# A change to a kernel

A Trainium2 kernel in raw Bass. Each change is traced through the code before it is run; then its result is given, and at the end why.

## The inputs

From the reference program:

~~~python
kernel_name = 'mk_flamingo_gated_d1_seqx_r4_28e059'
~~~

The reference program's inputs, by name, type and shape:

~~~text
x: float32 [16, 256, 512]
ctx_2048: float32 [16, 256, 512]
g_xattn: float32 [1]
g_ffn: float32 [1]
L0_xattn_time_decay: float32 [512]
L0_xattn_time_first: float32 [512]
L0_ffn_router: float32 [512, 8]
L0_ffn_w_up_gate: float32 [8, 512, 704]
L0_ffn_w_down: float32 [8, 352, 512]
L0_ffn_shared_w_up_gate: float32 [512, 2816]
L0_ffn_shared_w_down: float32 [1408, 512]
~~~

## The kernel

This version passes the check below. Parts that the changes do not touch are left out, as marked.

~~~python
from collections import namedtuple
from contextlib import ExitStack
import concourse.bass as bass
from concourse import mybir
F32, F16, U32 = mybir.dt.float32, mybir.dt.float16, mybir.dt.uint32
ALU, ACT, AX = mybir.AluOpType, mybir.ActivationFunctionType, mybir.AxisListType
P = 128
BATCH, STEPS, D = 16, 256, 512
KT = D // P
TILES = BATCH * STEPS // P
UNITS = BATCH
UT = STEPS // P
UN = UT * P
# ... lines 14 to 24 left out
JT = J // P
# ... lines 26 to 33 left out
FIRST_HELD = UNITS - HELD
HTILES = HELD * UT
SP_N = 3
LOOP = (1, 6)
STAGE_AT = {
    "stats_x": (-21, -16),
    "norm_k": (-19, -13),
    "turn_k": (-18, -12),
    "factors": (-16, -10),
    "turn_v": (-16, -10),
    "den": (-14, -9),
    "num": (-13, -8),
    "divide": (-12, -7),
    "turn_y": (-11, -6),
    "add_y": (-10, -5),
    "norm_x2": (-9, -4),
    "split_x": (-8, -3),
# ... lines 51 to 60 stand in the diff
            (1, 5): [9], (1, 7): [10]}
W_LOAD_AT = {(-2, 6): [4, 5], (-2, 9): [6, 7], (-1, 1): [8], (-1, 2): [9, 10]}
D_LOAD_AT = {(0, 3): range(0, 4), (0, 4): range(4, 8), (0, 5): range(8, JT)}
class Unit(namedtuple("Unit", "n i")):
    @property
    def v(self):
        return 2 * self.n + self.i
    @property
    def par(self):
        return self.i % 2
    @property
    def half(self):
        return self.n + self.i // 2
    @property
    def fixed(self):
        return isinstance(self.n, int)
    def shift(self, d):
        return Unit(self.n, self.i + d)
    def exists(self):
        return not self.fixed or 0 <= self.v < UNITS
    def tile(self, k):
        return UT * self.v + k
# ... lines 83 to 91 left out
LAST = [Route(GROUPS - 1, 14 * (GROUPS - 1), TILES - GT, UT), Route(GROUPS, 14 * (GROUPS - 1) + 12, TILES - UT, UT)]
# ... lines 93 to 97 left out
def build(nc, x, ctx_in, g_x, g_f, t_decay, t_first, router, w_ug, w_dn, s_ug, s_dn, out):
    es = ExitStack()
    with es:
# ... lines 101 to 104 left out
        def sem(name):
            return es.enter_context(nc.semaphore(name))
# ... lines 107 to 117 left out
        sU = wreg[:, 0:JT * 2048].rearrange("p (m g h k c) -> p m g h k c", m=JT, g=2, h=2, k=KT)
        sD = wreg[:, JT * 2048:JT * 3072].rearrange("p (j h c) -> p j h c", j=JT, h=2)
        hh = hreg[:, :].rearrange("p (u j h t) -> p u j h t", u=3, j=JT, h=2)
        ust = ([acc[:, (16 + 2 * m) * D:(18 + 2 * m) * D] for m in range(8)] +
               [hreg[:, HW + 2048 * r:HW + 2048 * (r + 1)].bitcast(F32) for r in range(2)] + [wsp[:, 0:1024]])
        ust = [t.rearrange("p (g k c) -> p g k c", g=2, k=KT) for t in ust]
# ... lines 124 to 166 left out
        assert fr[0] <= FIRST_HELD * UT * D
# ... lines 168 to 207 left out
        sp_waits = sem("sp_waits"); dve_waits = sem("dve_waits"); pool_waits = sem("pool_waits"); act_waits = sem("act_waits")
        tab_in = sem("tab_in"); tab_turned = sem("tab_turned")
        const_in = sem("const_in"); pmade = sem("pmade"); tabs = sem("tabs")
        exps = sem("exps"); consts = sem("consts"); rhi = sem("rhi"); rlo = sem("rlo")
        x_in = [[sem(f"x_in{p}{k}") for k in range(UT)] for p in range(2)]; v_in = [sem(f"v_in{r}") for r in range(2)]
        bn_done = [sem(f"bn{n}") for n in range(2)]; inv_done = [sem(f"inv{n}") for n in range(2)]
        k_norm = sem("k_norm"); k_turned = sem("k_turned"); v_turned = sem("v_turned"); v_used = sem("v_used")
        ek_ready = sem("ek_ready"); k2_ready = sem("k2_ready")
        d_used = sem("d_used"); scanned_d = sem("scanned_d"); summed_d = sem("summed_d"); nd_ready = sem("nd_ready")
        carried = sem("carried"); scanned = sem("scanned"); summed = sem("summed")
        rcp_done = sem("rcp_done"); y_done = sem("y_done"); y_turned = sem("y_turned"); x2_done = sem("x2_done")
        xln_ready = sem("xln_ready"); xhi_ready = sem("xhi_ready"); xlo_ready = sem("xlo_ready")
        xhl_stored = [sem(f"xhl_stored{r}") for r in range(2)]
        x_turned = [sem(f"x_turned{r}") for r in range(2)]
# ... lines 222 to 228 stand in the diff
        down_ready = sem("down_ready"); down_added = sem("down_added")
        rsteps = sem("rsteps"); pos_ready = sem("pos_ready"); diff_ready = sem("diff_ready"); wexp_ready = sem("wexp_ready")
        tr_steps = sem("tr_steps")
        slots_zeroed = sem("slots_zeroed"); zeros_made = sem("zeros_made"); slots_sent = sem("slots_sent")
        slots_back = sem("slots_back"); slots_turned = sem("slots_turned"); gidx_ready = sem("gidx_ready")
        eidx_ready = sem("eidx_ready")
        gathered = [sem(f"gathered{r}") for r in range(4)]
        xg_turned = [[sem(f"xg_turned{r}{t}") for t in range(2)] for r in range(2)]
        def pair_of(e, p):
            return e // 2 if isinstance(e, int) else (e - p) // 2
        def turn_done(e, p, j, t):
            q = EC * p + j
            return xg_turned[q % 2][t], 16 * (EC * pair_of(e, p) + q // 2 + 1)
        ew_in = [sem(f"ew_in{r}") for r in range(2)]
        ew_hi = sem("ew_hi"); ew_lo = sem("ew_lo")
        eup_ready = sem("eup_ready"); esilu_done = sem("esilu_done"); eh_ready = sem("eh_ready")
        ehhi_ready = sem("ehhi_ready"); ehlo_ready = sem("ehlo_ready")
        edown_ready = sem("edown_ready"); ostaged = sem("ostaged")
        rows_added = [sem(f"rows_added{r}") for r in range(2)]; stage_free = sem("stage_free"); moe_started = sem("moe_started")
        sums_in = sem("sums_in")
        combined = sem("combined"); out_stored = sem("out_stored")
# ... lines 250 to 264 left out
        def _(sp):
            def wait_alone(s, v):
                sp.wait_ge(s, v)
                sp.sem_inc(sp_waits, 1)
            def load_x(u, k):
                c = u.tile(k)
                sp.dma_start(acc_tile(c), x_rows[bass.ds(c * P, P), :]).then_inc(x_in[u.par][k], 16)
            def load_ctx(c, r):
                sp.dma_start(ctxb[r], ctx_rows[bass.ds(c * P, P), :]).then_inc(v_in[r], 16)
            def load_u(m):
                for g in range(2):
                    sp.dma_start(ust[m][:, g], ug_v[:, g, m]).then_inc(wu_in[m], 16)
            def load_d(j):
                sp.dma_start(dst[j], dn_v[:, j]).then_inc(wd_in[j], 16)
            def turn_and_store(u, k):
# ... lines 280 to 283 left out
                sp.dma_start_transpose(
                    xT[:, u.par, :, :, k * P:(k + 1) * P].rearrange("p h k t -> p (h k) t"), x16[k]).then_inc(x_turned[k], 16)
                sp.dma_start(xhl_d[bass.ds(c * P, P), :], x16[k]).then_inc(xhl_stored[k], 16)
            def start_sums(u):
                wait_alone(down_added, UT * u.v + UT)
                sp.dma_start(moe_d[bass.ds(u.v * UN, UN), :].rearrange("(j p) d -> p j d", p=P),
                             acc[:, bass.ds(u.v * UT * D, UT * D)].rearrange("p (j d) -> p j d", j=UT)).then_inc(moe_started, 16)
            def unit(u, first=0):
                for s in range(first, JT):
                    if s == 1 and not (u.fixed and not 2 <= u.v < FIRST_HELD + 2):
                        start_sums(u.shift(-2))
                    for v, k in tiles_at("turn_v", u, s):
                        if v.shift(1).exists():
                            wait_alone(v_turned, v.tile(k) + 1)
                            load_ctx(v.tile(k) + 2, k)
                    for m in W_LOAD_AT.get(key(u, s), ()):
                        load_u(m)
                    for v, k in tiles_at("split_x", u, s):
                        turn_and_store(v, k)
# ... lines 303 to 309 stand in the diff
                    if key(u, s) == (0, 7):
                        sp.wait_ge(pmade, PMADE)
                        sp.dma_start(moe_d[NTOK - HTILES * P:NTOK + 2 * P, :].rearrange("(p a) (b c) -> p (a b) c", p=P, c=P),
                                     zeros[:, :].unsqueeze(1).to_broadcast([P, (HTILES + 2) * KT, P])).then_inc(moe_started, 16)
            for k in range(UT):
                load_x(Unit(0, 0), k)
                load_ctx(k, k)
            load_u(0)
            for k in range(UT):
                load_x(Unit(0, 1), k)
            for m in range(1, 4):
                load_u(m)
            unit(Unit(0, -2), 1)
            for v in range(-1, 2):
                unit(Unit(0, v))
            with sp.Fori(*LOOP) as n:
                for i in range(2):
                    unit(Unit(n, i))
            for v in range(2 * LOOP[1], UNITS - 1):
                unit(Unit(0, v))
            def load_chunk(e, p, q):
                w = WCH * e + q
                r = (p + q) % 2
                if isinstance(e, int) and w < 2:
                    sp.wait_ge(xlo_ready, TILES)
                else:
                    wait_alone(ew_lo, w - 1)
                if q < 2 * KT:
                    k, g = q // 2, q % 2
                    src = w_ug[bass.ds(e, 1), k * P:(k + 1) * P, g * I:(g + 1) * I].rearrange("e k c -> (e k) c")
                    sp.dma_start(wst[r][:, 0:I], src).then_inc(ew_in[r], 16)
                else:
                    j = q - 2 * KT
                    src = w_dn[bass.ds(e, 1), j * P:j * P + IM[j], :].rearrange("e k c -> (e k) c")
                    sp.dma_start(wst[r][0:IM[j], :], src).then_inc(ew_in[r], 16)
            def turn_slots(e, p, j):
                cc = EC * e + j
                for t in range(2):
# ... lines 348 to 351 left out
                    sp.dma_start_transpose(
# ... lines 353 to 366 left out
            with sp.Fori(0, E // 2 - 1) as i:
# ... lines 368 to 371 left out
            for r in range(2):
                sp.wait_ge(rows_added[r], 16 * E * ET // 2)
            held = FIRST_HELD * UN
            sp.dma_start(sums, moe_d[held:NTOK, :].rearrange("(j p) d -> p j d", p=P)).then_inc(sums_in, 16)
            for lo in range(0, held, held // 2):
                sp.dma_start(out_rows[lo:lo + held // 2, :].rearrange("(p a) d -> p (a d)", p=P),
                             moe_d[lo:lo + held // 2, :].rearrange("(p a) d -> p (a d)", p=P)).then_inc(out_stored, 16)
            for c in range(FIRST_HELD * UT, TILES):
                sp.wait_ge(down_added, c + 1)
                sp.dma_start(out_rows[c * P:(c + 1) * P, :], acc[:, c * D:(c + 1) * D]).then_inc(out_stored, 16)
            sp.wait_ge(out_stored, 16 * (2 + HTILES))
            sp.wait_ge(moe_started, 16 * MOE_PARTS)
            for r in range(2):
                sp.wait_ge(xhl_stored[r], 16 * UNITS)
            sp.wait_ge(slots_sent, 16 * TOPK * TILES)
        @block.gpsimd
        def _(pool):
# ... lines 389 to 416 left out
            def inv_std(n, c):
                wait_alone(bn_done[n], 2 * c + 2)
                if not (isinstance(c, int) and c == 0):
                    wait_alone((k_norm, xhi_ready)[n], c)
                pool.tensor_scalar(ve[:, n:n + 1], mv[:, n, 1:2], EPS, None, ALU.add).then_inc(inv_done[n], 1)
                pool.wait_ge(inv_done[n], 3 * c + 1)
                pool.tensor_tensor(rstd[:, n:n + 1], ve[:, n:n + 1], mhalf[:, :], ALU.pow).then_inc(inv_done[n], 1)
                wait_alone(inv_done[n], 3 * c + 2)
                pool.tensor_scalar(nmr[:, n:n + 1], mv[:, n, 0:1], rstd[:, n:n + 1], -1.0, ALU.mult,
                                   ALU.mult).then_inc(inv_done[n], 1)
            def factors(c):
                first = isinstance(c, int) and c == 0
                if first:
                    pool.wait_ge(exps, 3)
                ekv = ek.rearrange("p (k t) -> p k t", k=KT)
                pool.wait_ge(ek_ready, c + 1)
                if not first:
                    pool.wait_ge(scanned, c)
                pool.tensor_tensor(scan_in[:, 1, :, 1:SEG], ekv, e12[:, 0, :].unsqueeze(2).to_broadcast([P, KT, P]),
                                   ALU.mult)
                if not first:
                    pool.wait_ge(y_done, c)
                pool.tensor_tensor(nd[:, 1], ekv, e12[:, 1, :].unsqueeze(2).to_broadcast([P, KT, P]),
                                   ALU.mult).then_inc(k2_ready, 1)
            def add_den(c):
                pool.wait_ge(d_used, c + 1)
                pool.wait_ge(scanned_d, c + 1)
                pool.tensor_tensor(nd[:, 1], nd[:, 1], scan_out[:, 1, :, 0:P], ALU.add).then_inc(summed_d, 1)
            def add_num(c):
                pool.wait_ge(scanned, c + 1)
                pool.tensor_tensor(nd[:, 0], nd[:, 0], scan_out[:, 0, :, 0:P], ALU.add).then_inc(summed, 1)
# ... lines 448 to 454 left out
            def split_up_lo(m):
                pool.wait_ge(wu_hi, m + 1)
                pool.tensor_tensor(sU[:, m, :, 1], ust[m], sU[:, m, :, 0], ALU.subtract).then_inc(wu_lo, 1)
            def split_down_lo(m):
                pool.wait_ge(wd_hi, m + 1)
                pool.tensor_tensor(sD[:, m, 1], dst[m], sD[:, m, 0], ALU.subtract).then_inc(wd_lo, 1)
            def hidden_lo(u, m):
# ... lines 462 to 464 left out
                pool.tensor_tensor(hh[:, u.par, m, 1, :], srng[:, r, :], hh[:, u.par, m, 0, :], ALU.subtract).then_inc(hlo_ready, 1)
            def unit(u, first=0):
                for s in range(first, JT):
# ... lines 468 to 471 left out
                    for v, k in tiles_at("factors", u, s):
                        factors(v.tile(k))
                    for v, k in tiles_at("den", u, s):
                        add_den(v.tile(k))
                    for v, k in tiles_at("num", u, s):
                        add_num(v.tile(k))
                    for v, k in tiles_at("add_y", u, s):
                        inv_std(1, v.tile(k))
                    for v, k in tiles_at("stats_x", u, s):
                        inv_std(0, v.tile(k))
                    for m in UP_LO_AT.get(key(u, s), ()):
                        split_up_lo(m)
                    for m in DN_LO_AT.get(key(u, s), ()):
                        split_down_lo(m)
                    if u.par == 0 and s > 7 and not (u.fixed and (u.v < 2 or u.v == UNITS - 2)):
                        for t in ((0,), (1,), (2, 3))[s - 8]:
                            send_slots(group_route(u.half - 1), t)
                    if u.fixed and u.v == UNITS - 3 and s == 10:
# ... lines 490 to 497 stand in the diff
                for i in range(2):
                    unit(Unit(n, i))
            for v in range(2 * LOOP[1], UNITS - 1):
                unit(Unit(0, v))
            for m in (JT - 2, JT - 1):
                hidden_lo(Unit(0, UNITS - 2), m)
            for r in LAST:
                for t in range(UT):
                    send_slots(r, t)
            pool.wait_ge(slots_sent, 16 * TOPK * TILES)
            pool.dma_start(tokt, slot_d[0:E * CAP, :].rearrange("(a b) o -> a b o", b=P)).then_inc(slots_back, 16)
            pool.wait_ge(gidx_ready, 3)
            for r in range(2):
                pool.wait_ge(xhl_stored[r], 16 * UNITS)
                pool.wait_ge(x_turned[r], 16 * UNITS)
# ... lines 513 to 553 left out
        def _(act):
# ... lines 555 to 572 left out
            def split_up_hi(m):
                act.wait_ge(wu_in[m], 32)
                act.activation(ust[m], ust[m], ACT.Copy, scale=WS).then_inc(wu_sc, 1)
                act.wait_ge(wu_sc, m + 1)
                act.activation(sU[:, m, :, 0], ust[m], ACT.Copy).then_inc(wu_hi, 1)
            def norm_k(c):
                if not (isinstance(c, int) and c == 0):
                    wait_alone(k_turned, c)
                wait_alone(inv_done[0], 3 * c + 3)
                act.activation(kbuf, acc_tile(c), ACT.Identity, bias=nmr[:, 0:1], scale=rstd[:, 0:1]).then_inc(k_norm, 1)
            def exp_k(c):
                act.wait_ge(k_turned, c + 1)
                if not (isinstance(c, int) and c == 0):
                    act.wait_ge(k2_ready, c)
                act.activation(ek, PT[:, :], ACT.Exp).then_inc(ek_ready, 1)
            def norm_x2(u, k):
                c = u.tile(k)
                if not (u.fixed and u.v == 0):
                    wait_alone(xlo_ready, c - 1)
                    wait_alone(xhl_stored[k], 16 * u.v)
                    wait_alone(x_turned[k], 16 * u.v)
                wait_alone(inv_done[1], 3 * c + 3)
                act.activation(xln[k], acc_tile(c), ACT.Identity, bias=nmr[:, 1:2], scale=rstd[:, 1:2]).then_inc(xln_ready, 1)
                act.activation(x16[k][:, 0:D], acc_tile(c), ACT.Identity, bias=nmr[:, 1:2],
                               scale=rstd[:, 1:2]).then_inc(xhi_ready, 1)
            def gate_factors():
                act.wait_ge(const_in, 16 * 3)
                act.activation(gates[:, 2:4], gates[:, 0:2], ACT.Tanh).then_inc(exps, 1)
                act.activation(rt_w[:, 0], rt_f[:, :, :], ACT.Copy, scale=WS).then_inc(rhi, 1)
# ... lines 602 to 604 left out
            def hidden_silu(u, m):
                n = JT * u.v + m
                r = m % SP_N
                act.wait_ge(up_ready, n + 1)
                free = ring_of(u, m)
                if free is not None:
                    act.wait_ge(hlo_ready, free)
                act.activation(srng[:, r, :], PU[r][:, 0:UN], ACT.Silu, scale=1.0 / WS).then_inc(silu_done, 1)
            def hidden_hi(u, m, buf):
                n = JT * u.v + m
                r = m % SP_N
                if m == 0:
# ... lines 617 to 623 stand in the diff
                        act.wait_ge(wd_lo, JT)
                        act.wait_ge(moe_started, 16 * MOE_PARTS)
                act.wait_ge(h_ready, n + 1)
                act.activation(hh[:, buf, m, 0, :], srng[:, r, :], ACT.Copy).then_inc(hhi_ready, 1)
            def buf_of(u):
                return 2 if u.fixed and u.v == UNITS - 1 else u.par
            def unit(u, first=0, also=None):
                for s in range(first, JT):
                    for v, k in tiles_at("norm_x2", u, s):
                        norm_x2(v, k)
                    for v, k in tiles_at("norm_k", u, s):
# ... lines 635 to 642 stand in the diff
                    elif u.par == 1 and s == 8 and not (u.fixed and u.v < 0):
                        exp_diff(group_route(u.half))
                    for m in UP_HI_AT.get(key(u, s), ()):
                        split_up_hi(m)
                    for m in DN_HI_AT.get(key(u, s), ()):
                        split_down_hi(m)
                    if not (u.fixed and u.v < 0):
                        if s > 0:
                            hidden_hi(u, s - 1, buf_of(u))
                        elif not (u.fixed and u.v == 0):
                            hidden_hi(u.shift(-1), JT - 1, u.shift(-1).par)
# ... lines 654 to 661 stand in the diff
                    unit(Unit(n, i))
            for v in range(2 * LOOP[1], UNITS - 1):
                unit(Unit(0, v))
            def weights_hi(e, p, q, half):
                r = (p + q) % 2
                act.wait_ge(ew_in[r], 16 * (WCH * half + (WCH * p + q) // 2 + 1))
                if q < 2 * KT:
                    act.activation(eU[p][:, q % 2, 0, q // 2], wst[r][:, 0:I], ACT.Copy, scale=WS).then_inc(ew_hi, 1)
                else:
                    j = q - 2 * KT
                    act.activation(eD[p][0:IM[j], j, 0], wst[r][0:IM[j], :], ACT.Copy, scale=WS).then_inc(ew_hi, 1)
            def expert_hidden(e, p, j, m):
# ... lines 674 to 700 left out
            unit(Unit(0, UNITS - 1), 0, lambda q: weights_hi(0, 0, q, 0))
            hidden_hi(Unit(0, UNITS - 1), JT - 1, 2)
# ... lines 703 to 710 left out
        def _(pe):
# ... lines 712 to 715 left out
            def turn_k(u, k):
                c = u.tile(k)
                pe.wait_ge(k_norm, c + 1)
                if not (u.fixed and u.v == 0):
                    pe.wait_ge(x2_done, c - 1)
                elif k == 1:
                    pe.wait_ge(ek_ready, 1)
                turn(PT, kbuf).then_inc(k_turned, 1)
            def turn_v(u, k):
                c = u.tile(k)
                if not (u.fixed and u.v == 0 and k == 0):
                    pe.wait_ge(v_used, c)
                else:
                    pe.wait_ge(exps, 3)
                pe.wait_ge(v_in[k], 16 * (u.v + 1))
                turn(PR, ctxb[k]).then_inc(v_turned, 1)
            def turn_y(u, k):
                c = u.tile(k)
                pe.wait_ge(y_done, c + 1)
                if u.fixed and u.v == UNITS - 1 and k == 1:
                    pe.wait_ge(x2_done, c)
                else:
                    pe.wait_ge(ek_ready, c + 2)
                turn(PT, nd[:, 0].rearrange("p k t -> p (k t)")).then_inc(y_turned, 1)
            def logits(u, k):
                c = u.tile(k)
                pe.wait_ge(x_turned[k], 16 * (u.v + 1))
                if isinstance(c, int) and c == 0:
                    pe.wait_ge(rlo, 1)
                else:
                    pe.wait_ge(logits_taken, c)
                if k == 1 and u.fixed and u.v == UNITS - 1:
                    pe.wait_ge(rsteps, LAST[0].base + LAST[0].pre + 1)
                elif k == 1 and u.par == 0 and not (u.fixed and u.v == 0):
                    r = group_route(u.half - 1)
                    pe.wait_ge(rsteps, r.base + r.pre + 1)
                for hl in range(2):
                    for kt in range(KT):
                        mm = pe.matmul(PL[:, 0:2 * E], xT[:, u.par, hl, kt, k * P:(k + 1) * P], rt_w[:, :, kt, :],
                                       start=(hl == 0 and kt == 0), stop=(hl == 1 and kt == KT - 1))
                mm.then_inc(logits_ready, 1)
            def positions(r, taken):
                pe.wait_ge(rsteps, r.base + r.pre)
                pe.wait_ge(logits_taken, taken)
                pe.matmul(PL[:, 0:r.nt * E], pref[:, 0, :], ohs[:, 0:r.nt, :], start=True, stop=False)
                pe.matmul(PL[:, 0:r.nt * E], pref[:, 1, :], ohx[:, 0:r.nt, :], start=False, stop=True).then_inc(pos_ready, 1)
            def up_pair(u, m, attend, attend_late):
                n = JT * u.v + m
                r = m % SP_N
                if m == 0:
# ... lines 766 to 772 stand in the diff
                done = 0
                for gu in range(2):
                    for kt in range(KT):
                        for a, b in ((0, 0), (0, 1), (1, 0)):
                            if done == 9:
                                attend()
                            if done == 18:
                                attend_late()
                            mm = pe.matmul(PU[r][:, gu * UN:(gu + 1) * UN], sU[:, m, gu, a, kt, :], xT[:, u.par, b, kt, :],
                                           start=(kt == 0 and a + b == 0), stop=(kt == KT - 1 and a == 1))
                            done += 1
                mm.then_inc(up_ready, 1)
            def turn_table():
                pe.wait_ge(slots_back, 16)
                pe.wait_ge(v_used, TILES)
                for n in range(2):
                    pe.transpose(PR[:, n * E * ET:(n + 1) * E * ET], tokt[:, :, n],
                                 ident[0:E * ET, 0:E * ET]).then_inc(slots_turned, 1)
            def down_block(u, j):
                if u.fixed and u.v == 0:
                    pe.wait_ge(wd_lo, j + 1)
                elif j == 0:
                    pe.wait_ge(down_added, UT * u.v)
                pe.wait_ge(hlo_ready, JT * u.v + j + 1)
                for t in range(UT):
# ... lines 798 to 802 left out
            def unit(u, first=0):
                for s in range(first, JT):
                    for v, k in tiles_at("turn_k", u, s):
                        turn_k(v, k)
                    def attend():
                        for v, k in tiles_at("turn_v", u, s):
                            turn_v(v, k)
                        for v, k in tiles_at("logits", u, s):
                            logits(v, k)
                        if u.fixed and u.v >= UNITS - 2:
                            if s == (7 if u.v == UNITS - 2 else 1):
                                positions(LAST[u.par], TILES - 1 + u.par)
                        elif u.par == 1 and s == 8 and not (u.fixed and u.v < 0):
                            positions(group_route(u.half), UT * u.v + 3)
# ... lines 817 to 829 stand in the diff
                            down_block(u.shift(-1), s)
# ... lines 831 to 838 stand in the diff
                    unit(Unit(n, i))
            for v in range(2 * LOOP[1], UNITS):
                unit(Unit(0, v))
            def up_chunk(e, p, j):
                cc = EC * e + j
                if j == 0:
                    pe.wait_ge(ew_lo, WCH * (e + 1))
                for t in range(2):
                    pe.wait_ge(*turn_done(e, p, j, t))
                for m in range(IT):
                    n = IT * cc + m
                    r = (p + j + m) % 2
# ... lines 851 to 853 left out
                    else:
                        pe.wait_ge(h_ready, JT * UNITS)
# ... lines 856 to 882 left out
            def held_down(u, t):
                PX = (PD, (PT, PR))[u % 2][t]
                if u == UNITS - 1:
                    pe.wait_ge(down_added, UT * (u - 2) + t + 1)
                buf = 2 if u == UNITS - 1 else u % 2
# ... lines 888 to 896 left out
            pe.wait_ge(down_added, FIRST_HELD * UT)
# ... lines 898 to 904 left out
            for u in range(FIRST_HELD + 1, UNITS):
                if u % 2 == 0:
                    pe.wait_ge(ostaged, ET * E)
                for t in range(UT):
                    held_down(u, t)
        @block.vector
        def _(dve):
# ... lines 912 to 914 left out
            def decay_table():
                dve.wait_ge(exps, 2)
                dve.tensor_copy(decay[:, :, 3:SEG], decay[:, :, 2].unsqueeze(2).to_broadcast([P, KT, SEG - 3])).then_inc(tabs, 1)
                dve.tensor_copy(decay[:, :, 1], decay[:, :, 2]).then_inc(tabs, 1)
                dve.memset(decay[:, :, 0], 0.0).then_inc(tabs, 1)
                dve.memset(lt[:, :], 0.0).then_inc(tabs, 1)
                dve.memset(topv[:, :], 0.0).then_inc(tabs, 1)
                dve.wait_ge(tabs, TABS - 1)
            def gate_table():
                dve.wait_ge(exps, 4)
                dve.tensor_scalar(gates[:, 0:1], gates[:, 3:4], 1.0 / (WS * HS), None, ALU.mult).then_inc(tabs, 1)
                dve.wait_ge(rhi, 1)
                dve.scalar_tensor_tensor(out=rt_w[:, 1], in0=rt_f[:, :, :], scalar=WS, in1=rt_w[:, 0],
                                         op0=ALU.mult, op1=ALU.subtract).then_inc(rlo, 1)
                dve.wait_ge(tabs, TABS)
# ... lines 930 to 938 left out
            def stats_x(u, k):
                wait_alone(x_in[u.par][k], 16 * (u.half + 1))
                stats(u.tile(k), 0)
            def den(u, k):
                c = u.tile(k)
                v = PR[:, :].rearrange("p (k t) -> p k t", k=KT)
                dve.wait_ge(k2_ready, c + 1)
                if k == 0:
                    dve.memset(scan_in[:, :, :, 0], 0.0).then_inc(carried, 1)
                    dve.memset(nd[:, 1, :, 0], 1.0).then_inc(nd_ready, 1)
                else:
                    dve.wait_ge(scanned, c)
                    dve.tensor_copy(scan_in[:, :, :, 0], scan_out[:, :, :, P]).then_inc(carried, 1)
                    dve.sem_inc(nd_ready, 1)
                dve.wait_ge(v_turned, c + 1)
                dve.wait_ge(nd_ready, c + 1)
                if not (u.fixed and u.v == 0 and k == 0):
                    dve.wait_ge(y_turned, c)
                dve.tensor_tensor(nd[:, 0], v, nd[:, 1], ALU.mult).then_inc(d_used, 1)
                dve.wait_ge(carried, c + 1)
                if not (u.fixed and u.v == 0 and k == 0):
                    dve.wait_ge(summed, c)
                dve.tensor_tensor_scan(scan_out[:, 1].rearrange("p k s -> p (k s)"), decay.rearrange("p k s -> p (k s)"),
                                       scan_in[:, 1].rearrange("p k s -> p (k s)"), 0.0, ALU.mult, ALU.add).then_inc(scanned_d, 1)
            def num(u, k):
                c = u.tile(k)
                v = PR[:, :].rearrange("p (k t) -> p k t", k=KT)
                dve.tensor_tensor(scan_in[:, 0, :, 1:SEG], v, scan_in[:, 1, :, 1:SEG], ALU.mult).then_inc(v_used, 1)
                dve.wait_ge(v_used, c + 1)
                dve.tensor_tensor_scan(scan_out[:, 0].rearrange("p k s -> p (k s)"), decay.rearrange("p k s -> p (k s)"),
                                       scan_in[:, 0].rearrange("p k s -> p (k s)"), 0.0, ALU.mult, ALU.add).then_inc(scanned, 1)
            def divide(c):
                wait_alone(summed_d, c + 1)
                dve.reciprocal(nd[:, 1], nd[:, 1]).then_inc(rcp_done, 1)
                dve.wait_ge(rcp_done, c + 1)
                dve.wait_ge(summed, c + 1)
                dve.tensor_tensor(nd[:, 0], nd[:, 0], nd[:, 1], ALU.mult).then_inc(y_done, 1)
            def add_y(c):
                dve.wait_ge(y_turned, c + 1)
                dve.scalar_tensor_tensor(out=acc_tile(c), in0=PT[:, :], scalar=gates[:, 2:3], in1=acc_tile(c),
                                         op0=ALU.mult, op1=ALU.add).then_inc(x2_done, 1)
                wait_alone(x2_done, c + 1)
                stats(c, 1)
            def split_x(u, k):
                c = u.tile(k)
                dve.wait_ge(xln_ready, c + 1)
                dve.wait_ge(xhi_ready, c + 1)
                dve.tensor_tensor(x16[k][:, D:2 * D], xln[k], x16[k][:, 0:D], ALU.subtract).then_inc(xlo_ready, 1)
            def choose_experts(c):
                dve.wait_ge(logits_ready, c + 1)
                dve.tensor_reduce(lt[:, :], PL[:, 0:2 * E].rearrange("p (n e) -> p e n", n=2), AX.X, ALU.add).then_inc(logits_taken, 1)
                wait_alone(logits_taken, c + 1)
                dve.max(top8[:, :], lt[:, :]).then_inc(top_steps, 1)
                wait_alone(top_steps, 4 * c + 1)
                dve.max_index(top8i[:, :], top8[:, :], lt[:, :]).then_inc(top_steps, 1)
# ... lines 994 to 999 stand in the diff
                dve.wait_ge(silu_done, n + 1)
                dve.scalar_tensor_tensor(out=srng[:, r, :], in0=PU[r][:, UN:2 * UN], scalar=HS / WS, in1=srng[:, r, :],
                                         op0=ALU.mult, op1=ALU.mult).then_inc(h_ready, 1)
            def hidden_lo(u, m, buf):
                n = JT * u.v + m
                r = m % SP_N
                dve.wait_ge(hlo_ready, n)
                dve.wait_ge(hhi_ready, n + 1)
                dve.tensor_tensor(hh[:, buf, m, 1, :], srng[:, r, :], hh[:, buf, m, 0, :], ALU.subtract).then_inc(hlo_ready, 1)
            def slot_indices():
                dve.wait_ge(slots_turned, 2)
# ... lines 1011 to 1026 left out
            def route_choices(r):
                wait_alone(top_steps, 4 * (r.c0 + r.nt))
                vg, tg, nt = chosen(topv, r), chosen(topi, r), r.nt
                dve.tensor_tensor(wexp[:, 0, 0:nt], vg[:, 1], vg[:, 0], ALU.subtract).then_inc(diff_ready, 1)
# ... lines 1031 to 1050 left out
            def address_slots(r):
# ... lines 1052 to 1063 left out
                tstep(r, 8, dve.tensor_tensor(sl, sl, tr, ALU.subtract))
# ... lines 1065 to 1071 left out
            def unit(u, first=0, also=None):
                for s in range(first, JT):
                    if not (u.fixed and u.v < 0):
# ... lines 1075 to 1077 left out
                        if u.fixed and u.v == UNITS - 1 and s >= 2:
                            hidden_lo(u, s - 2, 2)
                    if s == 0 and not (u.fixed and not 2 <= u.v < FIRST_HELD + 2):
                        for t in range(UT):
                            add_down(UT * (u.v - 2) + t, t, PD)
                    for v, k in tiles_at("add_y", u, s):
                        add_y(v.tile(k))
                    for v, k in tiles_at("choose", u, s):
                        if k == 1 and not (u.fixed and u.v == UNITS - 1):
                            choose_experts(v.tile(k))
                    if u.fixed and u.v == UNITS - 1 and s == 0:
                        choose_experts(TILES - 1)
                    for v, k in tiles_at("stats_x", u, s):
                        stats_x(v, k)
                    for v, k in tiles_at("split_x", u, s):
                        split_x(v, k)
# ... lines 1094 to 1106 stand in the diff
                    if u.fixed and u.v >= UNITS - 2:
                        if s == (5 if u.v == UNITS - 2 else 0):
                            route_choices(LAST[u.par])
                        if s == (8 if u.v == UNITS - 2 else 1):
                            route_slots(LAST[u.par])
                    elif u.par == 1 and not (u.fixed and u.v < 0):
                        if s == 7:
                            route_choices(group_route(u.half))
                        if s == 9:
                            take_positions(group_route(u.half))
                            if u.fixed and u.v == UNITS - 3:
                                count_slots(group_route(u.half))
                                address_slots(group_route(u.half))
                    elif not (u.fixed and u.v < 2):
                        if s == 5:
                            count_slots(group_route(u.half - 1))
                        if s == 7:
# ... lines 1124 to 1131 stand in the diff
                    unit(Unit(n, i))
            for v in range(2 * LOOP[1], UNITS - 1):
                unit(Unit(0, v))
            def weights_lo(e, p, q):
                w = WCH * e + q
                r = (p + q) % 2
                dve.wait_ge(ew_hi, w + 1)
                if q < 2 * KT:
                    dve.scalar_tensor_tensor(out=eU[p][:, q % 2, 1, q // 2], in0=wst[r][:, 0:I], scalar=WS,
                                             in1=eU[p][:, q % 2, 0, q // 2], op0=ALU.mult, op1=ALU.subtract).then_inc(ew_lo, 1)
                else:
                    j = q - 2 * KT
                    dve.scalar_tensor_tensor(out=eD[p][0:IM[j], j, 1], in0=wst[r][0:IM[j], :], scalar=WS,
                                             in1=eD[p][0:IM[j], j, 0], op0=ALU.mult, op1=ALU.subtract).then_inc(ew_lo, 1)
            def expert_hidden(e, p, j, m):
# ... lines 1147 to 1153 left out
                dve.tensor_tensor(eh[0:M, (p + j) % 2, m, 1, :], esr[r][0:M, :], eh[0:M, (p + j) % 2, m, 0, :],
                                  ALU.subtract).then_inc(ehlo_ready, 1)
# ... lines 1156 to 1165 left out
            unit(Unit(0, UNITS - 1), 0, lambda q: weights_lo(0, 0, q))
            end = Unit(0, UNITS - 1)
# ... lines 1168 to 1179 left out
            for t in range(HTILES):
                c = FIRST_HELD * UT + t
                dve.tensor_tensor(acc_tile(c), sums[:, t], acc_tile(c), ALU.add).then_inc(combined, 1)
            dve.wait_ge(combined, HTILES)
            for c in range(FIRST_HELD * UT, TILES):
                add_down(c, c % UT, (PD, (PT, PR))[c // UT % 2])
# ... lines 1186 to 1200 left out
~~~

## The check

Each version is built for the chip and then run in the instruction-level simulator with its race detector on. The run must end, and the outputs must be finite and agree with the reference within bounds. A version can fail by a data race, a semaphore race, a deadlock, NaN or inf, wrong values, a read of memory that it has not written, or a refusal by the build. The simulator fills memory that was never written with NaN and refuses most reads of bytes that still belong to an earlier tile.

## Change 1, to the kernel above

~~~diff
--- before.py
+++ after.py
@@ -51,10 +51,8 @@
     "logits": (-6, -1),
     "choose": (-6, 1),
 }
-UP_HI_AT = {(-2, 5): [0], (-2, 7): [1], (-2, 8): [2], (-2, 10): [3], (-1, 1): [4], (-1, 4): [5], (-1, 5): [6],
-            (-1, 6): [7], (-1, 9): [8], (-1, 10): [9], (0, 1): [10]}
-UP_LO_AT = {(-2, 7): [0], (-2, 9): [1], (-1, 2): [2], (-1, 4): [3], (-1, 5): [4], (-1, 9): [5], (-1, 10): [6],
-            (0, 0): [7], (0, 2): [8], (0, 4): [9], (0, 5): [10]}
+UP_HI_AT = {(0, 0): [9], (0, 1): [10]}
+UP_LO_AT = {(0, 0): [7], (0, 2): [8], (0, 4): [9], (0, 5): [10]}
 DN_HI_AT = {(0, 5): [0], (0, 6): [1], (0, 7): [2], (0, 9): [3], (0, 10): [4, 5], (1, 0): [6], (1, 1): [7],
             (1, 3): [8], (1, 5): [9], (1, 6): [10]}
 DN_LO_AT = {(0, 7): [0], (0, 8): [1], (0, 9): [2], (0, 10): [3], (1, 0): [4, 5], (1, 2): [6, 7], (1, 4): [8],
@@ -222,7 +220,7 @@
         logits_ready = sem("logits_ready"); logits_taken = sem("logits_taken"); top_steps = sem("top_steps")
         wu_in = [sem(f"wu_in{r}") for r in range(JT)]
         wd_in = [sem(f"wd_in{r}") for r in range(JT)]
-        wu_sc = sem("wu_sc"); wu_hi = sem("wu_hi"); wu_lo = sem("wu_lo")
+        wu_sc = sem("wu_sc"); wu_hi = sem("wu_hi"); wu_lo = sem("wu_lo"); wu_lo0 = sem("wu_lo0")
         wd_sc = sem("wd_sc"); wd_hi = sem("wd_hi"); wd_lo = sem("wd_lo")
         up_ready = sem("up_ready"); silu_done = sem("silu_done"); h_ready = sem("h_ready")
         hhi_ready = sem("hhi_ready"); hlo_ready = sem("hlo_ready")
@@ -303,7 +301,8 @@
                         if v.shift(2).exists():
                             if u.fixed and u.v in (1, 2):
                                 sp.wait_ge(wd_lo, 5 if u.v == 1 and k == 0 else 6 if u.v == 1 else JT)
-                                sp.wait_ge(wu_lo, JT)
+                                sp.wait_ge(wu_lo0, 1)
+                                sp.wait_ge(wu_lo, JT - 1)
                             load_x(v.shift(2), k)
                     for j in D_LOAD_AT.get(key(u, s), ()):
                         load_d(j)
@@ -490,8 +489,29 @@
                         send_slots(group_route(u.half), 0)
                     if u.fixed and u.v == UNITS - 2 and s in (0, 2, 4):
                         send_slots(group_route(u.half - 1), 1 + s // 2)
-            unit(Unit(0, -2), 1)
-            for v in range(-1, 2):
+            def prologue():
+                inv_std(0, 0)
+                factors(0)
+                inv_std(0, 1)
+                add_den(0)
+                add_num(0)
+                split_up_lo(1)
+                factors(1)
+                inv_std(0, 2)
+                add_den(1)
+                add_num(1)
+                inv_std(1, 0)
+                split_up_lo(2)
+                inv_std(1, 1)
+                factors(2)
+                inv_std(0, 3)
+                split_up_lo(3)
+                add_den(2)
+                add_num(2)
+                for m in range(4, 7):
+                    split_up_lo(m)
+            prologue()
+            for v in range(2):
                 unit(Unit(0, v))
             pool.wait_ge(slots_zeroed, 16)
             with pool.Fori(*LOOP) as n:
@@ -617,7 +637,7 @@
                     if u.fixed and u.v == 0:
                         act.wait_ge(slots_zeroed, 16)
                     elif u.fixed and u.v == 1:
-                        act.wait_ge(wu_lo, JT)
+                        act.wait_ge(wu_lo, JT - 1)
                     elif buf < 2:
                         act.wait_ge(down_ready, UT * (u.v - 1))
                     else:
@@ -635,8 +655,6 @@
                         norm_k(v.tile(k))
                     for v, k in tiles_at("turn_k", u, s):
                         exp_k(v.tile(k))
-                        if v.fixed and v.v == 0 and k == 0:
-                            gate_factors()
                     if u.fixed and u.v >= UNITS - 2:
                         if s == (6 if u.v == UNITS - 2 else 1):
                             exp_diff(LAST[u.par])
@@ -654,8 +672,27 @@
                         hidden_silu(u, s)
                         if also is not None:
                             also(s)
-            unit(Unit(0, -2), 1)
-            for v in range(-1, 2):
+            def prologue():
+                norm_k(0)
+                exp_k(0)
+                gate_factors()
+                split_up_hi(0)
+                norm_k(1)
+                exp_k(1)
+                split_up_hi(1)
+                norm_k(2)
+                split_up_hi(2)
+                exp_k(2)
+                norm_x2(Unit(0, 0), 0)
+                split_up_hi(3)
+                norm_x2(Unit(0, 0), 1)
+                norm_k(3)
+                split_up_hi(4)
+                exp_k(3)
+                for m in range(5, 9):
+                    split_up_hi(m)
+            prologue()
+            for v in range(2):
                 unit(Unit(0, v))
             with act.Fori(*LOOP) as n:
                 for i in range(2):
@@ -766,7 +803,7 @@
                     for k in range(UT):
                         pe.wait_ge(x_turned[k], 16 * (u.v + 1))
                 if u.fixed and u.v == 0:
-                    pe.wait_ge(wu_lo, m + 1)
+                    pe.wait_ge(*((wu_lo, m) if m else (wu_lo0, 1)))
                 free = ring_of(u, m)
                 if free is not None:
                     pe.wait_ge(h_ready, free)
@@ -817,13 +854,9 @@
                     def attend_late():
                         for v, k in tiles_at("turn_y", u, s):
                             turn_y(v, k)
-                    if u.fixed and u.v < 0:
-                        attend()
-                        attend_late()
-                    else:
-                        if u.fixed and u.v == UNITS - 1 and s == JT - 1:
-                            turn_table()
-                        up_pair(u, s, attend, attend_late)
+                    if u.fixed and u.v == UNITS - 1 and s == JT - 1:
+                        turn_table()
+                    up_pair(u, s, attend, attend_late)
                     if s > 0 and not (u.fixed and not 1 <= u.v <= FIRST_HELD):
                         down_block(u.shift(-1), s - 1)
                         if s == JT - 1:
@@ -831,8 +864,19 @@
             pe.wait_ge(pmade, PMADE)
             pe.wait_ge(tab_in, 32)
             pe.transpose(PR[:, 0:2 * KT], tab_rows, ident[0:2 * KT, 0:2 * KT]).then_inc(tab_turned, 1)
-            unit(Unit(0, -2), 1)
-            for v in range(-1, 2):
+            def prologue():
+                first, second = Unit(0, 0), Unit(0, 1)
+                for k in range(UT):
+                    turn_k(first, k)
+                    turn_v(first, k)
+                turn_y(first, 0)
+                turn_k(second, 0)
+                turn_y(first, 1)
+                logits(first, 0)
+                turn_v(second, 0)
+                turn_k(second, 1)
+            prologue()
+            for v in range(2):
                 unit(Unit(0, v))
             with pe.Fori(*LOOP) as n:
                 for i in range(2):
@@ -994,6 +1038,9 @@
                 dve.wait_ge(top_steps, 4 * c + 2)
                 dve.tensor_copy(topv[:, bass.ds(2 * c, 2)], top8[:, 0:2]).then_inc(top_steps, 1)
                 dve.tensor_copy(topi[:, bass.ds(2 * c, 2)], top8i[:, 0:2]).then_inc(top_steps, 1)
+            def split_first_lo():
+                dve.wait_ge(wu_hi, 1)
+                dve.tensor_tensor(sU[:, 0, :, 1], ust[0], sU[:, 0, :, 0], ALU.subtract).then_inc(wu_lo0, 1)
             def hidden(u, m):
                 n = JT * u.v + m
                 r = m % SP_N
@@ -1094,13 +1141,9 @@
                     for v, k in tiles_at("divide", u, s):
                         divide(v.tile(k))
                     for v, k in tiles_at("den", u, s):
-                        if v.fixed and v.v == 0 and k == 0:
-                            decay_table()
                         den(v, k)
                     for v, k in tiles_at("num", u, s):
                         num(v, k)
-                        if v.fixed and v.v == 0 and k == 0:
-                            gate_table()
                     for v, k in tiles_at("choose", u, s):
                         if k == 0:
                             choose_experts(v.tile(k))
@@ -1124,8 +1167,31 @@
                             address_slots(group_route(u.half - 1))
                     if also is not None:
                         also(s)
-            unit(Unit(0, -2), 1)
-            for v in range(-1, 2):
+            def prologue():
+                first, second = Unit(0, 0), Unit(0, 1)
+                for k in range(UT):
+                    stats_x(first, k)
+                decay_table()
+                den(first, 0)
+                num(first, 0)
+                gate_table()
+                split_first_lo()
+                divide(0)
+                stats_x(second, 0)
+                den(first, 1)
+                num(first, 1)
+                add_y(0)
+                divide(1)
+                split_x(first, 0)
+                add_y(1)
+                choose_experts(0)
+                stats_x(second, 1)
+                split_x(first, 1)
+                den(second, 0)
+                num(second, 0)
+                divide(2)
+            prologue()
+            for v in range(2):
                 unit(Unit(0, v))
             with dve.Fori(*LOOP) as n:
                 for i in range(2):
~~~

### Trace

1. The diff in its order.
   - UP_HI_AT keeps m = 9, 10 and UP_LO_AT keeps m = 7..10.
   - A new semaphore wu_lo0 appears.
   - The SP wait before load_x becomes wu_lo0 >= 1 plus wu_lo >= JT - 1.
   - Pool gets a hand-written prologue for units -2 and -1.
   - hidden_hi of unit 1 waits wu_lo >= JT - 1.
   - Act drops the gate_factors hook and gets a prologue.
   - PE's up_pair wait is re-indexed, the negative-unit branch goes, and PE gets a prologue.
   - DVE gains split_first_lo (ust[0], sU[:, 0]), drops the table hooks and gets a prologue.

2. The split of the up weights. JT is 11, since the tables run to m = 10. Act does hi for 0..8 in its prologue, then 9 at (0,0) and 10 at (0,1), so wu_hi rises in order to 11. Pool does lo for 1, 2, 3, then 4..6 in the prologue, then 7, 8, 9, 10. That is ten increments, so wu_lo = m after block m, and JT - 1 is the full count. PE's `(wu_lo, m) if m else (wu_lo0, 1)` therefore names the right block for m = 0, 1, 5 and 10.

3. Is ust[0] safe now that DVE reads it? `dve.wait_ge(wu_hi, 1)` precedes the subtract, and the hi activation follows `act.wait_ge(wu_sc, m + 1)`. Both inputs are in SBUF and the output is an F16 weight slice, the same operands Pool used; VectorE takes them. The bytes are acc tiles 16 and 17, which SP reloads only after wu_lo0 >= 1. The rewrite is covered.

4. Does hidden_hi of unit 1 need wu_lo0 as well? The hreg staging buffers that hidden_hi of unit 1 writes over are ust[8] and ust[9], both split by Pool, and wu_lo >= 10 covers them.

5. The prologues must issue every stage at positions -21 to -1, where unit 0 starts at 0 and unit 1 adds 11 to each entry of STAGE_AT. Pool:
   - Unit 0 tile stages: inv_std(0) -21, -16; factors -16, -10; den -14, -9; num -13, -8; add_y -10, -5.
   - Unit 1: stats -10, -5; factors -5; den -3; num -2.
   - The new list has inv_std(0, 0..3), factors 0..2, add_den 0..2, add_num 0..2 and inv_std(1, 0..1). It is complete.

6. Act: norm_k falls at -19, -13, -8, -2 and exp_k at -18, -12, -7, -1, four of each, all present. norm_x2 at -9 and -4 is present twice. gate_factors follows exp_k(0) as before, so exps reaches the values the tables wait for.

7. DVE: stats_x at -21, -16, -10, -5; den and num at three positions each; divide at -12, -7, -1; add_y at -10, -5; split_x at -8, -3; choose for tile 0 at -6. The list has all of them. choose for tile 1 is at +1, inside unit 0. decay_table precedes the first den, and gate_table precedes add_y(0), which reads gates[:, 2:3].

8. PE: turn_k at -18, -12, -7, -1; turn_v at -16, -10, -5; turn_y at -11, -6; logits `(-6, -1)`, so unit 0 needs logits(first, 0) at -6 and logits(first, 1) at -1. The new list holds four turn_k, three turn_v, two turn_y and `logits(first, 0)`. There is no logits(first, 1). Position -1 is demonstrably inside the prologue: `turn_k(second, 1)` sits at -12 + 11 = -1 and closes the list.

9. Could tile 1's logits be issued later? unit(Unit(0, 0)) on PE calls logits only through tiles_at. Its positions 0..10 meet unit 1's entries at 5 and 10, tiles 2 and 3. tiles_at itself is left out, but every other prologue entry agrees with this placement. No other printed PE call names tile 1's logits.

10. Follow the counts. After the prologue logits_ready is 1 and logits_taken is 1. DVE in unit 0 at s = 1 runs choose for k = 1: `dve.wait_ge(logits_ready, c + 1)` with c = 1 needs 2. The next PE increment comes from logits of tile 2 at s = 5, but before its matmuls PE executes `pe.wait_ge(logits_taken, c)` with c = 2. The second logits_taken increment is in choose_experts(1), which is the instruction sequence DVE is stuck in. DVE waits for PE and PE for DVE. PE may stop sooner: hidden(u, m) on DVE supplies h_ready, which its PU ring reuse needs. Either way nothing frees DVE.

11. Does something stop the run before that? Cross-engine order of the prologues:
   - turn_y(first, 0) waits ek_ready >= 2, from exp_k(1), whose turn_k(first, 1) is already issued.
   - turn_k(second, 0) waits x2_done >= 1 from add_y(0), which needs y_turned 1, already issued.
   - turn_y(first, 1) waits ek_ready >= 3. Act's exp_k(2) needs k_turned 3 and k2_ready 2; Pool's factors(1) needs y_done 1 from divide(0). All are ahead in their queues.
   - norm_k(2) needs inv_done[0] >= 9. Pool's inv_std(0, 2) needs stats_x(second, 0), which DVE issues before den(first, 1).
   - Pool's split_up_lo(1) needs wu_hi 2, which Act gives after exp_k(1). That needs only ek_ready's predecessor k2_ready 1, from factors(0), earlier on Pool.
   - DVE's split_first_lo needs wu_hi 1, from Act right after gate_factors, and its load is issued early by SP.
   - choose_experts(0) needs x_turned[0], from SP after split_x(first, 0).
   
   The prologue drains without a cycle.

12. Buffer reuse in the prologue keeps its guards: kbuf through k_turned, PT through x2_done and ek_ready, PR through v_used, nd through y_done, y_turned and summed. PL is written once and read under logits_ready. No unordered pair appears before the stall.

13. Weighing: the weight-split renumbering and wu_lo0 hold up. The missing tile-1 logits call is certain on every schedule and is reached in unit 0, at step 1 on DVE. Wrong values cannot be met first, since the count never lets DVE continue. The forecast is a run that hangs, with DVE on logits_ready >= 2.

Verdict before the run: it deadlocks (chance of passing: 3 in 100).

### Result

The version deadlocked.

~~~text
DeadlockException: Deadlock detected!
simulate(): machine quiescent with 8 timeline(s) still parked — deadlock:
  Core 0: DVE waits for PE, PE waits for ACT, ACT waits for DVE.
  The program has branches, so an instruction said to be still to come may never run.
  Core 0: DVE is stuck at I-10217 (TensorReduce, kernel.py:1033): logits_ready (Sem147) is 1 and must be >= 2. PE I-4753 (Matmult, kernel.py:791) would add 1, but comes 48 instructions after I-4702, where PE is stuck; 13 more instructions would add to it.
  Core 0: PE is stuck at I-4702 (EventSemaphore, just before kernel.py:751): k_norm (Sem123) is 4 and must be >= 5. ACT I-2769 (Activation, kernel.py:602) would add 1, but comes 4 instructions after I-2762, where ACT is stuck; 11 more instructions would add to it.
  Core 0: ACT is stuck at I-2762 (Activation, kernel.py:647): h_ready (Sem181) is 1 and must be >= 2. DVE I-10236 (TensorScalarPtr, kernel.py:1048) would add 1, but comes 12 instructions after I-10217, where DVE is stuck; 86 more instructions would add to it.
  Core 0: SP is stuck at I-103 (EventSemaphore, just before kernel.py:282): xlo_ready (Sem142) is 2 and must be >= 3. DVE I-10252 (TensorTensor, kernel.py:1030) would add 1, but comes 22 instructions after I-10217, where DVE is stuck; 13 more instructions would add to it.
  Core 0: PL is stuck at I-1138 (EventSemaphore, just before kernel.py:420): bn0 (Sem119) is 8 and must be >= 10. DVE I-10231 (BNStats, kernel.py:980) would add 1, but comes 9 instructions after I-1
~~~

## Trying a fix

Steps 8 to 10 found this: the PE prologue lacks `logits(first, 1)`. DVE's `logits_ready` is 1 and must be 2, at I-10217. PE, at I-4702, awaits `k_norm` 5 from ACT, whose I-2762 awaits DVE's `h_ready` 2. The call belongs after `turn_k(second, 1)`.

~~~diff
--- before.py
+++ after.py
@@ -876,4 +876,5 @@
                 turn_v(second, 0)
                 turn_k(second, 1)
+                logits(first, 1)
             prologue()
             for v in range(2):
~~~

The call raises `logits_ready` to 2 before unit 0. It needs `x_turned[1]` from the transpose behind `split_x(first, 1)`, and `logits_taken` 1 from `choose_experts(0)`; neither depends on a later PE instruction. The second wait also protects PL and orders the new increment after DVE's wait for 1. The other prologue lists recount complete. What remains is a fault in unit 1 or later, such as a left-out use of `wu_lo`, which the stall hid. Chance of passing: 90 in 100.

The patched version passed the check.

The pass confirms that the restored call fills the missing count and that no other fault shows in the simulator; the patched version was not run on a chip. The patch cures the fault and gives up nothing of the change. The forecast's "a fault in unit 1 or later" is too narrow, since DVE had stopped at step 1 of unit 0. Its left-out use of `wu_lo` was a guess.

## Why change 1 failed

Each engine runs its stream in order, so a count can be reached only if the instruction that raises it still stands where its engine can get to it. Before the change, PE's loop over units -2 and -1 followed `STAGE_AT` and issued both of unit 0's logits. A chip would hang too, since the wait cannot be met; the Trainium skill's page on debugging hangs lists unsatisfiable semaphore waits as a cause.

The trace in hindsight. The forecast of the trace was right, and steps 8 to 10 decided it. Step 10 left open where PE stops; the message settles it as the wait on `k_norm`, before the `logits_taken` wait, so the reported cycle runs through ACT.

Step 11 is false where it says of exp_k(1) "That needs only ek_ready's predecessor k2_ready 1": `exp_k` first waits `k_turned` >= 2 as well. PE's earlier `turn_k(first, 1)` gives that, so the conclusion stands, and the message's `bn0` of 8 and `k_norm` of 4 confirm that the `stats_x` and `norm_k` stages of the prologues ran.

Step 9 leaned on the left-out `tiles_at`; the pass of the patched version bears its placement out.

To carry over. When a loop over early pipeline stages is unrolled by hand, list every stage position that falls before step 0 for each engine and tick off each call, then compare each producer's count with the first wait in the remaining loop.
